# A change to a kernel

A Trainium2 kernel in raw Bass. Each change is traced through the code before it is run; then its result is given, and at the end why.

## The inputs

From the reference program:

~~~python
kernel_name = 'mk_cond_seq_d1_seqx_r2_b93546'
_drawn_inputs = setup_inputs
def setup_inputs(seed: int=0):
    np.random.seed(seed)
    _w = jnp.asarray
    def _rec_inputs():
        import jax
        import jax.numpy as jnp
        _rk = jax.random.key(seed)
        x = -1.528e-05 + 0.9999 * jax.random.normal(jax.random.fold_in(_rk, 1), (8, 512, 1024), jnp.float32)
        _lenS = 512 - jax.random.randint(jax.random.fold_in(_rk, 7), (8,), 0, max(1, 512 // 4) + 1, jnp.int32)
        _lenS2 = 512 - jax.random.randint(jax.random.fold_in(_rk, 8), (8,), 0, max(1, 512 // 4) + 1, jnp.int32)
        itok_B_1_2 = jax.random.randint(jax.random.fold_in(_rk, 11), (8,), 1, 3, jnp.int32)
        return (x, itok_B_1_2)
    x, itok_B_1_2 = _rec_inputs()
    def _L0_cond_setup():
        import jax, jax.numpy as jnp
        import numpy as np
        H = 1024
        K = 512
        R = 3
        B = 8
        S = 1024
        LN_EPS = 1e-05
        key = jax.random.key(seed)
        ks = jax.random.split(key, 8)
        sd_d = 1.0 / np.sqrt(H)
        sd_u = 1.0 / np.sqrt(K)
        return {'role': jax.random.randint(ks[0], (B,), 0, R), 'hidden_states': jax.random.normal(ks[1], (B, S, H), dtype=jnp.float32), 'W_down': jax.random.uniform(ks[2], (R, H, K), jnp.float32, -sd_d, sd_d), 'b_down': jax.random.uniform(ks[3], (R, K), jnp.float32, -sd_d, sd_d), 'W_up': jax.random.uniform(ks[4], (R, K, H), jnp.float32, -sd_u, sd_u), 'b_up': jax.random.uniform(ks[5], (R, H), jnp.float32, -sd_u, sd_u), 'gamma': jnp.ones((R, H), jnp.float32), 'beta': jnp.zeros((R, H), jnp.float32)}
    _L0_cond_all = _L0_cond_setup()
    _L0_cond_in = {k: v for k, v in _L0_cond_all.items() if k in ('W_down', 'b_down', 'W_up', 'b_up', 'gamma', 'beta')}
    del _L0_cond_all
    return {'x': x, 'itok_B_1_2': itok_B_1_2, 'L0_cond_W_down': _L0_cond_in['W_down'], 'L0_cond_b_down': _L0_cond_in['b_down'], 'L0_cond_W_up': _L0_cond_in['W_up'], 'L0_cond_b_up': _L0_cond_in['b_up'], 'L0_cond_gamma': _L0_cond_in['gamma'], 'L0_cond_beta': _L0_cond_in['beta']}
def setup_inputs(seed=0):
    import zlib
    import numpy as np
    out = dict(_drawn_inputs(seed))
    spreads = {'L0_cond_gamma': (1.0, 0.2), 'L0_cond_beta': (0.0, 0.1)}
    factors = {'L0_cond_b_down': 8.0}
    for name, (base, spread) in spreads.items():
        noise = np.random.default_rng([zlib.crc32(name.encode()), seed]).standard_normal(out[name].shape)
        drawn = base * np.exp(spread * noise) if base else spread * noise
        out[name] = jnp.asarray(drawn.astype(out[name].dtype))
    for name, factor in factors.items():
        out[name] = (out[name] * factor).astype(out[name].dtype)
    return out
~~~

## The kernel

This version passes the check below. Parts that the changes do not touch are left out, as marked.

~~~python
from contextlib import ExitStack
import concourse.bass as bass
from concourse import mybir
P = 128
LN_EPS = 1e-05
ALU = mybir.AluOpType
ACT = mybir.ActivationFunctionType
F32 = mybir.dt.float32
BF16 = mybir.dt.bfloat16
F32R = mybir.dt.float32r
I32 = mybir.dt.int32
def bass_role_adapter_layernorm(
    nc: bass.Bass,
    x: bass.AP,
    xT: bass.AP,
    roles: bass.AP,
    W_down: bass.AP,
    b_down_cols: bass.AP,
    W_up: bass.AP,
    b_up: bass.AP,
    gamma: bass.AP,
    beta: bass.AP,
    out: bass.AP,
):
    B, S, H = x.shape
    R, _, K = W_down.shape
    HC = H // P
    KC = K // P
    NT = S // P
    NLOAD = 4
    CPL = HC // NLOAD
    BANK = 512
    HALVES = H // BANK
    WARM_UP = 11
    EARLY = 2 * P
    assert KC == NLOAD and S == BANK and K == BANK and HALVES == 2 and NT == 4 and CPL == 2
    with ExitStack() as ctx:
        def sb(name, shape, dt):
            return ctx.enter_context(nc.sbuf_tensor(name, shape, dt))
        def sem(name):
            return ctx.enter_context(nc.semaphore(name))
        x_stage = sb("x_stage", [P, NLOAD, CPL * S], F32)
        wd_stage = sb("wd_stage", [P, NLOAD, CPL * K], F32)
        wu_stage = sb("wu_stage", [P, KC, H], F32)
        x_hi = sb("x_hi", [P, NLOAD, CPL * S], F32R)
        x_lo = sb("x_lo", [P, NLOAD, CPL * S], F32R)
        wd_hi = sb("wd_hi", [P, NLOAD, CPL * K], F32R)
        wd_lo = sb("wd_lo", [P, NLOAD, CPL * K], F32R)
        wu_hi = sb("wu_hi", [P, KC, H], F32R)
        wu_lo = sb("wu_lo", [P, KC, H], F32R)
        h_full = sb("h_full", [P, KC, S], F32)
        h_hi = sb("h_hi", [P, KC, S], F32R)
        h_lo = sb("h_lo", [P, KC, S], F32R)
        rows = sb("rows", [P, NT, H], F32)
        b_up_row = sb("b_up_row", [P, H], F32)
        gamma_row = sb("gamma_row", [P, H], F32)
        beta_row = sb("beta_row", [P, H], F32)
        b_down_all = sb("b_down_all", [P, R * KC], F32)
        roles_sb = sb("roles_sb", [1, B], I32)
        row_sum = sb("row_sum", [P, NT], F32)
        neg_mean = sb("neg_mean", [P, NT], F32)
        neg_mean_scaled = sb("neg_mean_scaled", [P, NT], F32)
        half_sums = sb("half_sums", [P, HALVES], F32)
        first_mean = sb("first_mean", [P, 2], F32)
        neg_shift = sb("neg_shift", [P, 1], F32)
        first_var_eps = sb("first_var_eps", [P, 1], F32)
        square_shift = sb("square_shift", [P, 1], F32)
        known_var = sb("known_var", [P, 1], F32)
        squares = sb("squares", [P, H], BF16)
        var = sb("var", [P, NT], F32)
        half_var = sb("half_var", [P, HALVES], F32)
        var_eps = sb("var_eps", [P, NT], F32)
        rstd = sb("rstd", [P, NT], F32)
        eps = sb("eps", [P, 1], F32)
        unused = sb("unused", [P, 1], F32)
        minus_half = sb("minus_half", [P, 1], F32)
        down_ps = ctx.enter_context(nc.psum_tensor("down_ps", [P, KC, BANK], F32))
        up_ps = ctx.enter_context(nc.psum_tensor("up_ps", [P, 2, H], F32))
        roles_landed = sem("roles_landed")
        b_down_landed = sem("b_down_landed")
        b_up_landed = sem("b_up_landed")
        gamma_landed = sem("gamma_landed")
        beta_landed = sem("beta_landed")
        x_landed = [sem(f"x_landed{i}") for i in range(NLOAD)]
        wd_landed = [sem(f"wd_landed{i}") for i in range(NLOAD)]
        first_x_landed = [sem(f"first_x_landed{i}") for i in range(NLOAD // 2)]
        first_wd_landed = [sem(f"first_wd_landed{i}") for i in range(NLOAD // 2)]
        early_wd_landed = sem("early_wd_landed")
        wu_landed = [sem(f"wu_landed{i}") for i in range(KC)]
        rows_landed = [sem(f"rows_landed{t}") for t in range(NT)]
        stored = [sem(f"stored{t}") for t in range(NT)]
        last_stored = sem("last_stored")
        x_hi_ready = sem("x_hi_ready")
        wd_hi_ready = sem("wd_hi_ready")
        first_x_hi = sem("first_x_hi")
        first_x_lo = sem("first_x_lo")
        early_wd_hi = sem("early_wd_hi")
        early_wd_lo = sem("early_wd_lo")
        first_wd_hi = sem("first_wd_hi")
        first_wd_lo = sem("first_wd_lo")
        wu_hi_ready = sem("wu_hi_ready")
        h_full_ready = sem("h_full_ready")
        h_hi_ready = sem("h_hi_ready")
        x_split = sem("x_split")
        wd_split = sem("wd_split")
        wu_split = sem("wu_split")
        h_split = sem("h_split")
        d_part_used = sem("d_part_used")
        down_ready = sem("down_ready")
        up_ready = sem("up_ready")
        last_half_ready = sem("last_half_ready")
        biased = sem("biased")
        summed = sem("summed")
        last_half_summed = sem("last_half_summed")
        first_mean_ready = sem("first_mean_ready")
        shift_ready = sem("shift_ready")
        recentred = sem("recentred")
        act_scaled = sem("act_scaled")
        pool_normed = sem("pool_normed")
        square_shift_ready = sem("square_shift_ready")
        known_var_ready = sem("known_var_ready")
        scaled_mean_ready = sem("scaled_mean_ready")
        mean_ready = sem("mean_ready")
        var_ready = sem("var_ready")
        half_var_ready = sem("half_var_ready")
        first_var_eps_ready = sem("first_var_eps_ready")
        constants_ready = sem("constants_ready")
        var_eps_ready = sem("var_eps_ready")
        rstd_ready = sem("rstd_ready")
        scaled = sem("scaled")
        normed = sem("normed")
        def x_src(batch):
            return xT[batch].rearrange("(n p c) s -> p n (c s)", n=NLOAD, c=CPL)
        def load_role(eng, batch):
            return eng.value_load(roles_sb[0:1, bass.ds(batch, 1)], min_val=0, max_val=R - 1)
        last_tile = up_ps[:, (NT - 1) % 2, :]
        FIRST_HALF, SECOND_HALF = slice(0, BANK), slice(BANK, H)
        PIECES = (FIRST_HALF, slice(BANK, BANK + BANK // 2))
        POOL_PIECE = slice(BANK + BANK // 2, H)
        centred = h_full[:, :, :].rearrange("p (t i) s -> p t (i s)", t=2)
        def is_first(batch):
            return isinstance(batch, int) and batch == 0
        def is_last(batch):
            return isinstance(batch, int) and batch == B - 1
        block = ctx.enter_context(nc.Block())
        @block.sync
        def _(sp):
            def wd_src(role):
                return W_down[role].rearrange("(n p c) k -> p n (c k)", n=NLOAD, c=CPL)
            def load_x_part(batch, i):
                sp.dma_start(x_stage[:, i, :], x_src(batch)[:, i, :]).then_inc(x_landed[i], 16)
            def load_wd_part(role, i):
                sp.dma_start(wd_stage[:, i, :], wd_src(role)[:, i, :]).then_inc(wd_landed[i], 16)
            def load_ahead(batch, role, i):
                sp.wait_ge(x_split, NLOAD * (batch - 1) + i + 1)
                load_x_part(batch, i)
                sp.wait_ge(wd_split, NLOAD * (batch - 1) + i + 1)
                load_wd_part(role, i)
            def load_wu_part(role, i):
                sp.dma_start(wu_stage[:, i, :], W_up[role, i * P:(i + 1) * P, :]).then_inc(wu_landed[i], 16)
            def load_rows(b, t):
                if not is_first(b):
                    sp.wait_ge(stored[t], 16 * b)
                sp.dma_start(rows[:, t, :], x[b, t * P:(t + 1) * P, :]).then_inc(rows_landed[t], 16)
            def load_role_row(row, param, role, landed):
                sp.dma_start(row[:, :], param[bass.ds(role, 1), :].partition_broadcast(P)).then_inc(landed, 16)
            def store_last(t):
                b = B - 1
                sp.wait_ge(normed, NT * b + t + 1)
                sp.dma_start(out[b, t * P:(t + 1) * P, :], rows[:, t, :]).then_inc(stored[t], 16)
            def load_first_rows(b):
                load_rows(b, 0)
                load_rows(b, 1)
            def steps(b):
                first, last = is_first(b), is_last(b)
                role = load_role(sp, b)
                if not first:
                    load_rows(b, 2)
                    sp.wait_ge(normed, NT * b)
                load_role_row(gamma_row, gamma, role, gamma_landed)
                load_role_row(beta_row, beta, role, beta_landed)
                if first:
                    load_rows(b, 2)
                load_rows(b, 3)
                if last:
                    return
                next_role = load_role(sp, b + 1)
                if first:
# ... lines 189 to 194 left out
                load_role_row(b_up_row, b_up, next_role, b_up_landed)
                if isinstance(b, int) and b + 2 == B:
                    load_first_rows(b + 1)
                    return
                role_after = load_role(sp, b + 2)
                load_ahead(b + 2, role_after, 0)
# ... lines 201 to 204 left out
            def load_first_x(i, c, landed):
                chunk = slice(c * S, (c + 1) * S)
                sp.dma_start(x_stage[:, i, chunk], x_src(0)[:, i, chunk]).then_inc(landed, 16)
            def load_first_wd(i, cols, landed):
                sp.dma_start(wd_stage[:, i, cols], wd_src(first_role)[:, i, cols]).then_inc(landed, 16)
            sp.dma_start(roles_sb[:, :], roles).then_inc(roles_landed, 16)
            sp.wait_ge(roles_landed, 16)
            first_role = nc.s_assert_within(sp.value_load(roles_sb[0:1, 0:1]), min_val=0, max_val=R - 1,
                                            skip_runtime_bounds_check_because="the value is checked on ScalarE")
            load_first_wd(0, slice(0, EARLY), early_wd_landed)
            load_first_wd(0, slice(EARLY, K), first_wd_landed[0])
# ... lines 216 to 230 left out
                steps(b)
            steps(B - 2)
            steps(B - 1)
            for t in range(NT - 1):
                store_last(t)
            for i, piece in enumerate(PIECES):
                sp.wait_ge(normed, NT * B + i)
                sp.dma_start(out[B - 1, (NT - 1) * P:NT * P, piece], rows[:, NT - 1, piece]).then_inc(last_stored, 16)
            for t in range(NT - 1):
                sp.wait_ge(stored[t], 16 * B)
            sp.wait_ge(stored[NT - 1], 16 * (B - 1))
            sp.wait_ge(last_stored, 16 * (len(PIECES) + 1))
        @block.tensor
        def _(pe):
            PASSES = ((wd_hi, x_hi), (wd_hi, x_lo), (wd_lo, x_hi))
            def down(n, c, kc, down_pass, start=False, stop=False):
                wd_part, x_part = PASSES[down_pass]
                return pe.matmul(down_ps[:, kc, :], wd_part[:, n, c * K + kc * P:c * K + (kc + 1) * P],
                                 x_part[:, n, c * S:(c + 1) * S], start=start, stop=stop)
            def up(t, kc, halves=range(HALVES)):
                for h_part, wu_part in ((h_hi, wu_hi), (h_hi, wu_lo), (h_lo, wu_hi)):
                    for i in halves:
                        half = slice(i * BANK, (i + 1) * BANK)
                        mm = pe.matmul(up_ps[:, t % 2, half], h_part[:, kc, t * P:(t + 1) * P], wu_part[:, kc, half],
                                       start=(kc == 0 and h_part is h_hi and wu_part is wu_hi),
                                       stop=(kc == KC - 1 and h_part is h_lo))
                return mm
            def first_chunk():
                pe.wait_ge(first_x_hi, 1)
                for kc in range(EARLY // P):
                    pe.wait_ge(early_wd_hi, kc + 1)
                    down(0, 0, kc, 0, start=True)
                    pe.wait_ge(first_x_lo, 1)
                    down(0, 0, kc, 1)
                pe.wait_ge(early_wd_lo, 1)
                for kc in range(EARLY // P):
                    down(0, 0, kc, 2)
                for down_pass in range(len(PASSES)):
                    if down_pass == 0:
                        pe.wait_ge(first_wd_hi, 1)
                    elif down_pass == 2:
                        pe.wait_ge(first_wd_lo, 1)
                    for kc in range(EARLY // P, KC):
                        down(0, 0, kc, down_pass, start=(down_pass == 0))
            def chunk(n, c):
                for down_pass in range(len(PASSES)):
                    if down_pass == 0:
                        pe.wait_ge(x_hi_ready if c else first_x_hi, n + 1)
                        pe.wait_ge(wd_hi_ready if c else first_wd_hi, n + 1)
                    elif down_pass == 1:
                        pe.wait_ge(x_split if c else first_x_lo, n + 1)
                    else:
                        pe.wait_ge(wd_split if c else first_wd_lo, n + 1)
                    for kc in range(KC):
                        mm = down(n, c, kc, down_pass)
                return mm
            def steps(b):
                first = is_first(b)
                if not first:
                    pe.wait_ge(h_split, KC * b)
                for n in range(NLOAD // 2):
                    parts = NLOAD * b + n + 1
                    if first:
                        if n == 0:
                            first_chunk()
                        else:
                            chunk(n, 0)
                        mm = chunk(n, 1)
                        mm.then_inc(d_part_used, 1)
                        continue
                    for down_pass in range(len(PASSES)):
                        if down_pass == 0:
                            pe.wait_ge(x_hi_ready, parts)
                            pe.wait_ge(wd_hi_ready, parts)
                        elif down_pass == 1:
                            pe.wait_ge(x_split, parts)
                        elif down_pass == 2:
                            pe.wait_ge(wd_split, parts)
                        for c in range(CPL):
                            for kc in range(KC):
                                mm = down(n, c, kc, down_pass, start=(n == 0 and down_pass == 0 and c == 0))
                    mm.then_inc(d_part_used, 1)
                if first:
                    pe.wait_ge(x_split, NLOAD - 1)
                    pe.wait_ge(wd_split, NLOAD - 1)
                    for kc in range(KC):
                        for c in range(CPL):
                            for down_pass in range(len(PASSES)):
                                down(NLOAD - 2, c, kc, down_pass)
                for kc in range(KC):
                    for n in range(NLOAD - 1 if first else NLOAD // 2, NLOAD):
                        if kc == 0:
                            pe.wait_ge(x_split, NLOAD * b + n + 1)
                            pe.wait_ge(wd_split, NLOAD * b + n + 1)
                        for c in range(CPL):
                            for down_pass in range(len(PASSES)):
                                mm = down(n, c, kc, down_pass,
                                          stop=(n == NLOAD - 1 and c == CPL - 1 and down_pass == len(PASSES) - 1))
                    mm.then_inc(down_ready, 1)
                for t in range(NT):
                    if t < 2:
                        if not first:
                            pe.wait_ge(summed, NT * b - 2 + t + 1)
                    else:
                        pe.wait_ge(summed, NT * b + t - 1)
                    if is_last(b) and t == NT - 1:
                        for i in range(HALVES):
                            for kc in range(KC):
                                mm = up(t, kc, [i])
                            mm.then_inc(last_half_ready, 1)
                        continue
                    for kc in range(KC):
                        if t == 0:
                            pe.wait_ge(wu_split, KC * b + kc + 1)
                            pe.wait_ge(h_split, KC * b + kc + 1)
                        mm = up(t, kc)
                    mm.then_inc(up_ready, 1)
            for _ in range(WARM_UP):
                pe.matmul(up_ps[:, 0, 0:BANK], nc.const_aps.tensor(1.0, [P, P], BF16),
                          nc.const_aps.tensor(1.0, [P, BANK], BF16), start=True, stop=True)
            steps(0)
            with pe.Fori(1, B - 1) as b:
                steps(b)
            steps(B - 1)
        @block.scalar
        def _(act):
            def round_x_part(batch, i):
                act.wait_ge(x_landed[i], 16 * (batch + 1))
                act.copy(x_hi[:, i, :], x_stage[:, i, :]).then_inc(x_hi_ready, 1)
            def round_wd_part(batch, i):
                act.wait_ge(wd_landed[i], 16 * (batch + 1))
                act.copy(wd_hi[:, i, :], wd_stage[:, i, :]).then_inc(wd_hi_ready, 1)
            def round_first(hi, stage, i, chunk, landed, ready):
                act.wait_ge(landed, 16)
                act.copy(hi[:, i, chunk], stage[:, i, chunk]).then_inc(ready, 1)
            def round_next_x(b, i):
                if i < NLOAD // 2:
                    act.wait_ge(d_part_used, (NLOAD // 2) * b + i + 1)
                else:
                    act.wait_ge(down_ready, KC * (b + 1))
                round_x_part(b + 1, i)
            def round_next_part(b, i):
                round_next_x(b, i)
                round_wd_part(b + 1, i)
            def round_wu(b, i):
                act.wait_ge(wu_landed[i], 16 * (b + 1))
                act.copy(wu_hi[:, i, :], wu_stage[:, i, :]).then_inc(wu_hi_ready, 1)
            def store(b, t):
                act.wait_ge(normed, NT * b + t + 1)
                act.dma_start(out[b, t * P:(t + 1) * P, :], rows[:, t, :]).then_inc(stored[t], 16)
            def gelu(b, kc, role):
                act.wait_ge(down_ready, KC * b + kc + 1)
                if not is_first(b):
                    act.wait_ge(normed, NT * b)
                bias = b_down_all[:, bass.ds(role * KC + kc, 1)]
                act.activation(h_full[:, kc, :], down_ps[:, kc, :], ACT.Gelu, bias=bias).then_inc(h_full_ready, 1)
                act.wait_ge(h_full_ready, KC * b + kc + 1)
                act.copy(h_hi[:, kc, :], h_full[:, kc, :]).then_inc(h_hi_ready, 1)
            def variance(b, t):
                tiles = NT * b + t + 1
                act.wait_ge(summed, tiles)
                act.mul(neg_mean_scaled[:, t:t + 1], row_sum[:, t:t + 1], -1.0 / H * H ** -0.5).then_inc(scaled_mean_ready, 1)
                act.mul(neg_mean[:, t:t + 1], row_sum[:, t:t + 1], -1.0 / H).then_inc(mean_ready, 1)
                act.wait_ge(scaled_mean_ready, tiles)
                act.activation(squares[:, :], rows[:, t, :], ACT.Square, bias=neg_mean_scaled[:, t:t + 1],
                               scale=H ** -0.5, accum_out=var[:, t:t + 1]).then_inc(var_ready, 1)
            def last_variance():
                second = slice(BANK, H)
                act.wait_ge(last_half_summed, 1)
                act.mul(first_mean[:, 0:1], half_sums[:, 0:1], -1.0 / BANK * H ** -0.5).then_inc(first_mean_ready, 1)
                act.mul(first_mean[:, 1:2], half_sums[:, 0:1], -1.0 / BANK).then_inc(first_mean_ready, 1)
                act.wait_ge(first_mean_ready, 1)
                act.activation(squares[:, 0:BANK], last_tile[:, 0:BANK], ACT.Square, bias=first_mean[:, 0:1],
                               scale=H ** -0.5, accum_out=half_var[:, 0:1]).then_inc(half_var_ready, 1)
                act.wait_ge(first_mean_ready, 2)
                act.activation(last_tile[:, FIRST_HALF], last_tile[:, FIRST_HALF], ACT.Identity,
                               bias=first_mean[:, 1:2]).then_inc(recentred, 1)
                act.wait_ge(last_half_summed, 2)
                act.activation(squares[:, second], last_tile[:, second], ACT.Square,
                               scale=H ** -0.5, accum_out=half_var[:, 1:2]).then_inc(half_var_ready, 1)
            def scale_last_columns():
                t = NT - 1
                act.wait_ge(scaled, NT * B + 1)
                act.wait_ge(rstd_ready, NT * B)
                act.mul(centred[:, t % 2, POOL_PIECE], last_tile[:, POOL_PIECE], rstd[:, t:t + 1]).then_inc(act_scaled, 1)
            def store_last_columns():
                t = NT - 1
                act.wait_ge(pool_normed, 1)
                act.dma_start(out[B - 1, t * P:NT * P, POOL_PIECE], rows[:, t, POOL_PIECE]).then_inc(last_stored, 16)
            def first_steps():
                role = load_role(act, 0)
                for i in range(KC):
                    round_wu(0, i)
                round_next_x(0, 0)
                gelu(0, 0, role)
                round_wd_part(1, 0)
                for kc in range(1, KC):
                    gelu(0, kc, role)
                round_next_part(0, 1)
                variance(0, 0)
                round_next_part(0, 2)
                variance(0, 1)
                store(0, 0)
                round_next_part(0, 3)
# ... lines 435 to 467 left out
            act.wait_ge(constants_ready, 2)
            act.activation(unused[:, :], eps[:, :], ACT.Gelu)
            round_first(x_hi, x_stage, 0, slice(0, S), first_x_landed[0], first_x_hi)
            round_first(wd_hi, wd_stage, 0, slice(0, P), early_wd_landed, early_wd_hi)
# ... lines 472 to 483 left out
            act.wait_ge(roles_landed, 16)
            act.wait_ge(b_down_landed, 16)
            first_steps()
            with act.Fori(1, B - 1) as b:
                steps(b)
            steps(B - 1)
            last_variance()
            scale_last_columns()
            store_last_columns()
        @block.gpsimd
        def _(pool):
            def inverse_deviation(b, t):
                pool.wait_ge(var_ready, NT * b + t + 1)
                pool.tensor_tensor(var_eps[:, t:t + 1], var[:, t:t + 1], eps[:, :], ALU.add).then_inc(var_eps_ready, 1)
                pool.wait_ge(var_eps_ready, NT * b + t + 1)
                pool.tensor_tensor(rstd[:, t:t + 1], var_eps[:, t:t + 1], minus_half[:, :],
                                   ALU.pow).then_inc(rstd_ready, 1)
            def last_inverse_deviation():
                t = NT - 1
                pool.wait_ge(half_var_ready, 1)
                pool.tensor_tensor(first_var_eps[:, :], half_var[:, 0:1], eps[:, :], ALU.add).then_inc(first_var_eps_ready, 1)
                pool.wait_ge(shift_ready, 1)
                pool.tensor_tensor(square_shift[:, :], neg_shift[:, :], neg_shift[:, :], ALU.mult).then_inc(square_shift_ready, 1)
                pool.wait_ge(square_shift_ready, 1)
                pool.wait_ge(first_var_eps_ready, 1)
                pool.tensor_tensor(known_var[:, :], first_var_eps[:, :], square_shift[:, :],
                                   ALU.subtract).then_inc(known_var_ready, 1)
                pool.wait_ge(known_var_ready, 1)
                pool.wait_ge(half_var_ready, 2)
                pool.tensor_tensor(var_eps[:, t:t + 1], half_var[:, 1:2], known_var[:, :], ALU.add).then_inc(var_eps_ready, 1)
                pool.wait_ge(var_eps_ready, NT * B)
                pool.tensor_tensor(rstd[:, t:t + 1], var_eps[:, t:t + 1], minus_half[:, :],
                                   ALU.pow).then_inc(rstd_ready, 1)
            def finish_last_columns():
                t = NT - 1
                pool.wait_ge(beta_landed, 16 * B)
                pool.wait_ge(act_scaled, 1)
                pool.tensor_tensor(rows[:, t, POOL_PIECE], centred[:, t % 2, POOL_PIECE], beta_row[:, POOL_PIECE],
                                   ALU.add).then_inc(pool_normed, 1)
            pool.memset(eps[:, :], LN_EPS).then_inc(constants_ready, 1)
            pool.memset(minus_half[:, :], -0.5).then_inc(constants_ready, 1)
            pool.wait_ge(constants_ready, 2)
            with pool.Fori(0, B - 1) as b:
                for t in range(NT):
                    inverse_deviation(b, t)
            for t in range(NT - 1):
                inverse_deviation(B - 1, t)
            last_inverse_deviation()
            finish_last_columns()
        @block.vector
        def _(dve):
            def split_x_part(batch, i):
                dve.wait_ge(x_hi_ready, NLOAD * batch + i + 1)
                dve.tensor_tensor(x_lo[:, i, :], x_stage[:, i, :], x_hi[:, i, :].bitcast(F32),
                                  ALU.subtract).then_inc(x_split, 1)
            def split_wd_part(batch, i):
                dve.wait_ge(wd_hi_ready, NLOAD * batch + i + 1)
                dve.tensor_tensor(wd_lo[:, i, :], wd_stage[:, i, :], wd_hi[:, i, :].bitcast(F32),
                                  ALU.subtract).then_inc(wd_split, 1)
            def split_first(lo, stage, hi, i, chunk, hi_ready, ready):
                dve.wait_ge(hi_ready, i + 1)
                dve.tensor_tensor(lo[:, i, chunk], stage[:, i, chunk], hi[:, i, chunk].bitcast(F32),
                                  ALU.subtract).then_inc(ready, 1)
            def split_first_part():
                split_first(x_lo, x_stage, x_hi, 0, slice(0, S), first_x_hi, first_x_lo)
                dve.wait_ge(early_wd_hi, 2)
                split_first(wd_lo, wd_stage, wd_hi, 0, slice(0, EARLY), early_wd_hi, early_wd_lo)
                split_first(wd_lo, wd_stage, wd_hi, 0, slice(EARLY, K), first_wd_hi, first_wd_lo)
                split_first(x_lo, x_stage, x_hi, 0, slice(S, CPL * S), x_hi_ready, x_split)
                split_first(wd_lo, wd_stage, wd_hi, 0, slice(K, CPL * K), wd_hi_ready, wd_split)
            def split_wu(b, i):
                dve.wait_ge(wu_hi_ready, KC * b + i + 1)
                dve.tensor_tensor(wu_lo[:, i, :], wu_stage[:, i, :], wu_hi[:, i, :].bitcast(F32),
                                  ALU.subtract).then_inc(wu_split, 1)
            def split_h(b, kc):
                dve.wait_ge(h_hi_ready, KC * b + kc + 1)
                dve.tensor_tensor(h_lo[:, kc, :], h_full[:, kc, :], h_hi[:, kc, :].bitcast(F32),
                                  ALU.subtract).then_inc(h_split, 1)
            def bias_tile(b, t):
                if t == 0:
                    dve.wait_ge(b_up_landed, 16 * (b + 1))
                dve.wait_ge(rows_landed[t], 16 * (b + 1))
                dve.tensor_tensor(rows[:, t, :], rows[:, t, :], b_up_row[:, :], ALU.add).then_inc(biased, 1)
            def sum_tile(b, t):
                dve.wait_ge(biased, NT * b + t + 1)
                dve.wait_ge(up_ready, NT * b + t + 1)
                dve.scalar_tensor_tensor(out=rows[:, t, :], in0=up_ps[:, t % 2, :], scalar=1.0,
                                         in1=rows[:, t, :], op0=ALU.mult, op1=ALU.add,
                                         accum_out=row_sum[:, t:t + 1]).then_inc(summed, 1)
            def sum_first_half():
                t, half = NT - 1, slice(0, BANK)
                dve.wait_ge(biased, NT * B)
                dve.wait_ge(last_half_ready, 1)
                dve.scalar_tensor_tensor(out=last_tile[:, half], in0=last_tile[:, half], scalar=1.0,
                                         in1=rows[:, t, half], op0=ALU.mult, op1=ALU.add,
                                         accum_out=half_sums[:, 0:1]).then_inc(last_half_summed, 1)
            def sum_second_half():
                t, half = NT - 1, slice(BANK, H)
                dve.wait_ge(first_mean_ready, 2)
                dve.wait_ge(last_half_ready, 2)
                dve.scalar_tensor_tensor(out=last_tile[:, half], in0=last_tile[:, half], scalar=first_mean[:, 1:2],
                                         in1=rows[:, t, half], op0=ALU.add, op1=ALU.add,
                                         accum_out=half_sums[:, 1:2]).then_inc(last_half_summed, 1)
            def last_norm():
                t = NT - 1
                dve.wait_ge(last_half_summed, 2)
                dve.tensor_scalar(neg_shift[:, :], half_sums[:, 1:2], -1.0 / H, None, ALU.mult).then_inc(shift_ready, 1)
                dve.wait_ge(shift_ready, 1)
                dve.wait_ge(recentred, 1)
                for i, half in enumerate((FIRST_HALF, SECOND_HALF)):
                    dve.wait_ge(half_var_ready, i + 1)
                    dve.scalar_tensor_tensor(out=last_tile[:, half], in0=last_tile[:, half], scalar=neg_shift[:, :],
                                             in1=gamma_row[:, half], op0=ALU.add, op1=ALU.mult).then_inc(scaled, 1)
                dve.wait_ge(rstd_ready, NT * B)
                for i, piece in enumerate(PIECES):
                    dve.wait_ge(scaled, NT * B + i)
                    if i == 1:
                        dve.wait_ge(act_scaled, 1)
                    dve.scalar_tensor_tensor(out=rows[:, t, piece], in0=last_tile[:, piece],
                                             scalar=rstd[:, t:t + 1], in1=beta_row[:, piece],
                                             op0=ALU.mult, op1=ALU.add).then_inc(normed, 1)
            def centre_tile(b, t):
                if t == 0:
                    dve.wait_ge(gamma_landed, 16 * (b + 1))
                dve.wait_ge(mean_ready, NT * b + t + 1)
                dve.scalar_tensor_tensor(out=centred[:, t % 2, :], in0=rows[:, t, :], scalar=neg_mean[:, t:t + 1],
                                         in1=gamma_row[:, :], op0=ALU.add, op1=ALU.mult).then_inc(scaled, 1)
            def finish_tile(b, t):
                if t == 0:
                    dve.wait_ge(beta_landed, 16 * (b + 1))
                dve.wait_ge(var_ready, NT * b + t + 1)
                dve.wait_ge(rstd_ready, NT * b + t + 1)
                dve.wait_ge(scaled, NT * b + t + 1)
                dve.scalar_tensor_tensor(out=rows[:, t, :], in0=centred[:, t % 2, :], scalar=rstd[:, t:t + 1],
                                         in1=beta_row[:, :], op0=ALU.mult, op1=ALU.add).then_inc(normed, 1)
            def first_steps():
                for i in range(KC):
                    split_wu(0, i)
                split_x_part(1, 0)
                split_h(0, 0)
                split_wd_part(1, 0)
                for kc in range(1, KC):
                    split_h(0, kc)
                bias_tile(0, 0)
                bias_tile(0, 1)
                sum_tile(0, 0)
                up_steps(0)
# ... lines 631 to 659 left out
            def steps(b):
                down_steps(b)
                split_x_part(b + 1, 0)
                split_wd_part(b + 1, 0)
                sum_tile(b, 0)
                up_steps(b)
            def last_steps():
                b = B - 1
                down_steps(b)
                bias_tile(b, 2)
                bias_tile(b, 3)
                for t in range(NT - 2):
                    sum_tile(b, t)
                    centre_tile(b, t)
                    finish_tile(b, t)
                sum_tile(b, NT - 2)
                centre_tile(b, NT - 2)
                sum_first_half()
                finish_tile(b, NT - 2)
                sum_second_half()
                last_norm()
            split_first_part()
            split_first(x_lo, x_stage, x_hi, 1, slice(0, S), first_x_hi, first_x_lo)
            split_first(wd_lo, wd_stage, wd_hi, 1, slice(0, K), first_wd_hi, first_wd_lo)
            split_first(x_lo, x_stage, x_hi, 1, slice(S, CPL * S), x_hi_ready, x_split)
            split_first(wd_lo, wd_stage, wd_hi, 1, slice(K, CPL * K), wd_hi_ready, wd_split)
            for i in range(2, NLOAD):
                split_x_part(0, i)
                split_wd_part(0, i)
            first_steps()
            with dve.Fori(1, B - 1) as b:
                steps(b)
            last_steps()
def kernel(**inputs):
    import numpy as np
    import concourse.bacc as bacc
    from concourse.bass_utils import run_bass_kernel_spmd
    x = np.ascontiguousarray(inputs["x"])
    roles = np.ascontiguousarray(inputs["itok_B_1_2"])
    b_down = np.ascontiguousarray(inputs["L0_cond_b_down"])
    R, K = b_down.shape
# ... lines 701 to 712 left out
    args = [nc.dram_tensor(name, a.shape, mybir.dt.from_np(a.dtype), kind="ExternalInput").ap()
            for name, a in arrays.items()]
    out = nc.dram_tensor("out", x.shape, mybir.dt.from_np(x.dtype), kind="ExternalOutput").ap()
    bass_role_adapter_layernorm(nc, *args, out)
    result = run_bass_kernel_spmd(nc, [arrays], core_ids=[0])
    return result.results[0]["out"]
~~~

## The check

Each version is built for the chip and then run in the instruction-level simulator with its race detector on. The run must end, and the outputs must be finite and agree with the reference within bounds. A version can fail by a data race, a semaphore race, a deadlock, NaN or inf, wrong values, a read of memory that it has not written, or a refusal by the build. The simulator fills memory that was never written with NaN and refuses most reads of bytes that still belong to an earlier tile. The race detector takes semaphore waits and drains, with what follows from them, as order. Queue order serves between TensorE's matmuls and transposes, except in the row-tile case below; on another engine it does not order a compute instruction's write after an earlier compute instruction's read, whatever the distance. It also counts as data races, when nothing orders them, two engines on one PSUM bank and 32-partition quadrant, reads included; two matmuls from different row tiles of one tiling mode into one bank and quadrant; and two Pool instructions in which different Q7 cores both read or both write the same 16 partitions, the cores being counted from each operand's start partition. A wait on an engine's compute instruction covers its earlier compute instructions. Most reads of SBUF or PSUM bytes last written under another tensor's name are refused, padding included.

## Change 1, to the kernel above

~~~diff
--- before.py
+++ after.py
@@ -60,15 +60,16 @@
         row_sum = sb("row_sum", [P, NT], F32)
         neg_mean = sb("neg_mean", [P, NT], F32)
         neg_mean_scaled = sb("neg_mean_scaled", [P, NT], F32)
-        half_sums = sb("half_sums", [P, HALVES], F32)
+        part_sums = sb("part_sums", [P, 3], F32)
         first_mean = sb("first_mean", [P, 2], F32)
         neg_shift = sb("neg_shift", [P, 1], F32)
         first_var_eps = sb("first_var_eps", [P, 1], F32)
+        two_var_eps = sb("two_var_eps", [P, 1], F32)
         square_shift = sb("square_shift", [P, 1], F32)
         known_var = sb("known_var", [P, 1], F32)
         squares = sb("squares", [P, H], BF16)
         var = sb("var", [P, NT], F32)
-        half_var = sb("half_var", [P, HALVES], F32)
+        part_var = sb("part_var", [P, 3], F32)
         var_eps = sb("var_eps", [P, NT], F32)
         rstd = sb("rstd", [P, NT], F32)
         eps = sb("eps", [P, 1], F32)
@@ -108,10 +109,10 @@
         d_part_used = sem("d_part_used")
         down_ready = sem("down_ready")
         up_ready = sem("up_ready")
-        last_half_ready = sem("last_half_ready")
+        last_part_ready = sem("last_part_ready")
         biased = sem("biased")
         summed = sem("summed")
-        last_half_summed = sem("last_half_summed")
+        last_part_summed = sem("last_part_summed")
         first_mean_ready = sem("first_mean_ready")
         shift_ready = sem("shift_ready")
         recentred = sem("recentred")
@@ -122,8 +123,9 @@
         scaled_mean_ready = sem("scaled_mean_ready")
         mean_ready = sem("mean_ready")
         var_ready = sem("var_ready")
-        half_var_ready = sem("half_var_ready")
+        part_var_ready = sem("part_var_ready")
         first_var_eps_ready = sem("first_var_eps_ready")
+        two_var_eps_ready = sem("two_var_eps_ready")
         constants_ready = sem("constants_ready")
         var_eps_ready = sem("var_eps_ready")
         rstd_ready = sem("rstd_ready")
@@ -137,6 +139,8 @@
         FIRST_HALF, SECOND_HALF = slice(0, BANK), slice(BANK, H)
         PIECES = (FIRST_HALF, slice(BANK, BANK + BANK // 2))
         POOL_PIECE = slice(BANK + BANK // 2, H)
+        LAST_PARTS = (FIRST_HALF, PIECES[1], POOL_PIECE)
+        LAST_BANKS = (last_tile[:, FIRST_HALF], last_tile[:, PIECES[1]], down_ps[:, 0, 0:BANK // 2])
         centred = h_full[:, :, :].rearrange("p (t i) s -> p t (i s)", t=2)
         def is_first(batch):
             return isinstance(batch, int) and batch == 0
@@ -247,13 +251,19 @@
                 wd_part, x_part = PASSES[down_pass]
                 return pe.matmul(down_ps[:, kc, :], wd_part[:, n, c * K + kc * P:c * K + (kc + 1) * P],
                                  x_part[:, n, c * S:(c + 1) * S], start=start, stop=stop)
-            def up(t, kc, halves=range(HALVES)):
+            def up(t, kc):
                 for h_part, wu_part in ((h_hi, wu_hi), (h_hi, wu_lo), (h_lo, wu_hi)):
-                    for i in halves:
+                    for i in range(HALVES):
                         half = slice(i * BANK, (i + 1) * BANK)
                         mm = pe.matmul(up_ps[:, t % 2, half], h_part[:, kc, t * P:(t + 1) * P], wu_part[:, kc, half],
                                        start=(kc == 0 and h_part is h_hi and wu_part is wu_hi),
                                        stop=(kc == KC - 1 and h_part is h_lo))
+                return mm
+            def up_last(kc, part, bank):
+                for h_part, wu_part in ((h_hi, wu_hi), (h_hi, wu_lo), (h_lo, wu_hi)):
+                    mm = pe.matmul(bank, h_part[:, kc, (NT - 1) * P:NT * P], wu_part[:, kc, part],
+                                   start=(kc == 0 and h_part is h_hi and wu_part is wu_hi),
+                                   stop=(kc == KC - 1 and h_part is h_lo))
                 return mm
             def first_chunk():
                 pe.wait_ge(first_x_hi, 1)
@@ -334,10 +344,10 @@
                     else:
                         pe.wait_ge(summed, NT * b + t - 1)
                     if is_last(b) and t == NT - 1:
-                        for i in range(HALVES):
+                        for part, bank in zip(LAST_PARTS, LAST_BANKS):
                             for kc in range(KC):
-                                mm = up(t, kc, [i])
-                            mm.then_inc(last_half_ready, 1)
+                                mm = up_last(kc, part, bank)
+                            mm.then_inc(last_part_ready, 1)
                         continue
                     for kc in range(KC):
                         if t == 0:
@@ -395,19 +405,20 @@
                 act.activation(squares[:, :], rows[:, t, :], ACT.Square, bias=neg_mean_scaled[:, t:t + 1],
                                scale=H ** -0.5, accum_out=var[:, t:t + 1]).then_inc(var_ready, 1)
             def last_variance():
-                second = slice(BANK, H)
-                act.wait_ge(last_half_summed, 1)
-                act.mul(first_mean[:, 0:1], half_sums[:, 0:1], -1.0 / BANK * H ** -0.5).then_inc(first_mean_ready, 1)
-                act.mul(first_mean[:, 1:2], half_sums[:, 0:1], -1.0 / BANK).then_inc(first_mean_ready, 1)
+                act.wait_ge(last_part_summed, 1)
+                act.mul(first_mean[:, 0:1], part_sums[:, 0:1], -1.0 / BANK * H ** -0.5).then_inc(first_mean_ready, 1)
+                act.mul(first_mean[:, 1:2], part_sums[:, 0:1], -1.0 / BANK).then_inc(first_mean_ready, 1)
                 act.wait_ge(first_mean_ready, 1)
                 act.activation(squares[:, 0:BANK], last_tile[:, 0:BANK], ACT.Square, bias=first_mean[:, 0:1],
-                               scale=H ** -0.5, accum_out=half_var[:, 0:1]).then_inc(half_var_ready, 1)
+                               scale=H ** -0.5, accum_out=part_var[:, 0:1]).then_inc(part_var_ready, 1)
                 act.wait_ge(first_mean_ready, 2)
                 act.activation(last_tile[:, FIRST_HALF], last_tile[:, FIRST_HALF], ACT.Identity,
                                bias=first_mean[:, 1:2]).then_inc(recentred, 1)
-                act.wait_ge(last_half_summed, 2)
-                act.activation(squares[:, second], last_tile[:, second], ACT.Square,
-                               scale=H ** -0.5, accum_out=half_var[:, 1:2]).then_inc(half_var_ready, 1)
+                for i in (1, 2):
+                    part = LAST_PARTS[i]
+                    act.wait_ge(last_part_summed, i + 1)
+                    act.activation(squares[:, part], last_tile[:, part], ACT.Square,
+                                   scale=H ** -0.5, accum_out=part_var[:, i:i + 1]).then_inc(part_var_ready, 1)
             def scale_last_columns():
                 t = NT - 1
                 act.wait_ge(scaled, NT * B + 1)
@@ -500,17 +511,20 @@
                                    ALU.pow).then_inc(rstd_ready, 1)
             def last_inverse_deviation():
                 t = NT - 1
-                pool.wait_ge(half_var_ready, 1)
-                pool.tensor_tensor(first_var_eps[:, :], half_var[:, 0:1], eps[:, :], ALU.add).then_inc(first_var_eps_ready, 1)
+                pool.wait_ge(part_var_ready, 1)
+                pool.tensor_tensor(first_var_eps[:, :], part_var[:, 0:1], eps[:, :], ALU.add).then_inc(first_var_eps_ready, 1)
+                pool.wait_ge(first_var_eps_ready, 1)
+                pool.wait_ge(part_var_ready, 2)
+                pool.tensor_tensor(two_var_eps[:, :], part_var[:, 1:2], first_var_eps[:, :], ALU.add).then_inc(two_var_eps_ready, 1)
                 pool.wait_ge(shift_ready, 1)
                 pool.tensor_tensor(square_shift[:, :], neg_shift[:, :], neg_shift[:, :], ALU.mult).then_inc(square_shift_ready, 1)
                 pool.wait_ge(square_shift_ready, 1)
-                pool.wait_ge(first_var_eps_ready, 1)
-                pool.tensor_tensor(known_var[:, :], first_var_eps[:, :], square_shift[:, :],
+                pool.wait_ge(two_var_eps_ready, 1)
+                pool.tensor_tensor(known_var[:, :], two_var_eps[:, :], square_shift[:, :],
                                    ALU.subtract).then_inc(known_var_ready, 1)
                 pool.wait_ge(known_var_ready, 1)
-                pool.wait_ge(half_var_ready, 2)
-                pool.tensor_tensor(var_eps[:, t:t + 1], half_var[:, 1:2], known_var[:, :], ALU.add).then_inc(var_eps_ready, 1)
+                pool.wait_ge(part_var_ready, 3)
+                pool.tensor_tensor(var_eps[:, t:t + 1], part_var[:, 2:3], known_var[:, :], ALU.add).then_inc(var_eps_ready, 1)
                 pool.wait_ge(var_eps_ready, NT * B)
                 pool.tensor_tensor(rstd[:, t:t + 1], var_eps[:, t:t + 1], minus_half[:, :],
                                    ALU.pow).then_inc(rstd_ready, 1)
@@ -573,25 +587,26 @@
             def sum_first_half():
                 t, half = NT - 1, slice(0, BANK)
                 dve.wait_ge(biased, NT * B)
-                dve.wait_ge(last_half_ready, 1)
+                dve.wait_ge(last_part_ready, 1)
                 dve.scalar_tensor_tensor(out=last_tile[:, half], in0=last_tile[:, half], scalar=1.0,
                                          in1=rows[:, t, half], op0=ALU.mult, op1=ALU.add,
-                                         accum_out=half_sums[:, 0:1]).then_inc(last_half_summed, 1)
-            def sum_second_half():
-                t, half = NT - 1, slice(BANK, H)
+                                         accum_out=part_sums[:, 0:1]).then_inc(last_part_summed, 1)
+            def sum_part(i):
+                t, part = NT - 1, LAST_PARTS[i]
                 dve.wait_ge(first_mean_ready, 2)
-                dve.wait_ge(last_half_ready, 2)
-                dve.scalar_tensor_tensor(out=last_tile[:, half], in0=last_tile[:, half], scalar=first_mean[:, 1:2],
-                                         in1=rows[:, t, half], op0=ALU.add, op1=ALU.add,
-                                         accum_out=half_sums[:, 1:2]).then_inc(last_half_summed, 1)
+                dve.wait_ge(last_part_ready, i + 1)
+                dve.scalar_tensor_tensor(out=last_tile[:, part], in0=LAST_BANKS[i], scalar=first_mean[:, 1:2],
+                                         in1=rows[:, t, part], op0=ALU.add, op1=ALU.add,
+                                         accum_out=part_sums[:, i:i + 1]).then_inc(last_part_summed, 1)
             def last_norm():
                 t = NT - 1
-                dve.wait_ge(last_half_summed, 2)
-                dve.tensor_scalar(neg_shift[:, :], half_sums[:, 1:2], -1.0 / H, None, ALU.mult).then_inc(shift_ready, 1)
+                dve.wait_ge(last_part_summed, 3)
+                dve.tensor_scalar(neg_shift[:, :], part_sums[:, 2:3], part_sums[:, 1:2], -1.0 / H,
+                                  ALU.add, ALU.mult).then_inc(shift_ready, 1)
                 dve.wait_ge(shift_ready, 1)
                 dve.wait_ge(recentred, 1)
                 for i, half in enumerate((FIRST_HALF, SECOND_HALF)):
-                    dve.wait_ge(half_var_ready, i + 1)
+                    dve.wait_ge(part_var_ready, 3 if i else 1)
                     dve.scalar_tensor_tensor(out=last_tile[:, half], in0=last_tile[:, half], scalar=neg_shift[:, :],
                                              in1=gamma_row[:, half], op0=ALU.add, op1=ALU.mult).then_inc(scaled, 1)
                 dve.wait_ge(rstd_ready, NT * B)
@@ -676,7 +691,8 @@
                 centre_tile(b, NT - 2)
                 sum_first_half()
                 finish_tile(b, NT - 2)
-                sum_second_half()
+                sum_part(1)
+                sum_part(2)
                 last_norm()
             split_first_part()
             split_first(x_lo, x_stage, x_hi, 1, slice(0, S), first_x_hi, first_x_lo)
~~~

### Trace

1. The hunks in order.
- SBUF: `half_sums` becomes `part_sums` [P,3], `half_var` becomes `part_var` [P,3], and `two_var_eps` [P,1] is new.
- Semaphores: `last_half_ready`, `last_half_summed` and `half_var_ready` are renamed to `last_part_*` and `part_var_ready`. `two_var_eps_ready` is new.
- Names: `LAST_PARTS` is columns 0:512, 512:768 and 768:1024. `LAST_BANKS` is two slices of `last_tile` plus `down_ps[:, 0, 0:256]`.
- TensorE: `up` loses its `halves` argument. `up_last` writes one part into one bank view. The last tile now runs three groups.
- ScalarE: `last_variance` squares three parts instead of two.
- GpSimd: `last_inverse_deviation` gains one add through `two_var_eps`.
- VectorE: `sum_part(i)` replaces `sum_second_half`. `last_norm` adds two sums and waits for `part_var_ready` 3. `last_steps` calls `sum_part(1)` and `sum_part(2)`.

2. Space. The large tensors per partition are three stages of 16 KiB (48), six split buffers of 16 KiB (96), three h buffers of 8 KiB (24), `rows` 16, three row buffers 12 and `squares` 2. That is 198 KiB plus small columns, against about 208 KiB usable. The growth is a few columns, so there is room. One more semaphore fits.

3. PSUM layout. `down_ps` is [P,4,512] F32, four banks; call them D0 to D3. `up_ps` is [P,2,1024], four banks; call them U0 to U3. `last_tile` is `up_ps[:, 1, :]` because (4-1)%2 = 1, so it covers U2 (columns 0:512) and U3 (columns 512:1024). `PIECES[1]` and `POOL_PIECE` both lie in U3, at bytes 0:1024 and 1024:2048 of that bank. The third matmul group goes to D0.

4. TensorE groups. For part 0, kc runs 0 to 3 with three passes; `start` is true only at kc 0 with `h_hi` and `wu_hi`, and `stop` at kc 3 with `h_lo`. N is 512. Part 1 has N 256 into U3, and part 2 has N 256 into D0. `rhs` is `wu_part[:, kc, part]`, also 256 columns, so shapes match. Each group has a bank to itself, so no `start` clears another open group's bits. `last_part_ready` goes to 1, 2, 3.

5. Does the write to D0 run over a pending read of `down_ps`? The last readers are `gelu(B-1, kc)` on ScalarE. TensorE passed `pe.wait_ge(h_split, KC * b + kc + 1)` for all kc at t = 0. That increment follows `h_hi_ready`, which follows `h_full_ready`, which the gelu activation raises. The D0 write is ordered after the gelu reads.

6. Do the U2 and U3 writes for t = 3 come after tile 1's read? `pe.wait_ge(summed, NT * b + t - 1)` is 4b+2, so tile 1 was summed. ScalarE and VectorE read tiles 0 to 2 afterwards from `rows`, not PSUM. That closes the reuse.

7. `sum_first_half` waits `last_part_ready` 1 and works in U2. TensorE is then writing U3 or D0. The banks differ, which is fine.

8. `sum_part(1)`: waits `first_mean_ready` 2 and `last_part_ready` 2, reads and writes U3 columns 512:768, and raises `last_part_summed` to 2. TensorE's third group is in D0, so no conflict there. ScalarE may be recentring U2 meanwhile, another bank.

9. `sum_part(2)`: waits `first_mean_ready` 2 and `last_part_ready` 3. It reads `in0=LAST_BANKS[2]`, in D0, and writes `out=last_tile[:, part]`, columns 768:1024, which is U3. It has one PSUM tensor input; `in1` is `rows` in SBUF and the output is F32, so the operands are legal. The last writer of these columns before ScalarE's third square is this instruction, and that square waits `last_part_summed` 3, so there is no stale operand.

10. Who else is in U3 at that time? ScalarE's loop at i = 1 waits `last_part_summed` 2, then runs `act.activation(squares[:, part], last_tile[:, part], ACT.Square,` reading U3 columns 512:768. Its wait is met as soon as `sum_part(1)` completes. VectorE proceeds to `sum_part(2)` at once if the third group is done. Is anything ordering the two? VectorE would have to wait on `part_var_ready` 2, but `sum_part(2)` waits only `first_mean_ready` 2 and `last_part_ready` 3.

11. Could one of those waits imply it? `first_mean_ready` 2 is raised by the second `act.mul`, before either square. `last_part_ready` 3 comes from TensorE, which waits on nothing from ScalarE after `summed`. In the reverse direction ScalarE waits `last_part_summed` 2, which `sum_part(1)` raises, not 3. So neither access is ordered with the other.

12. All 128 partitions are involved on both sides, so every quadrant of U3 is shared. The columns are disjoint, but the Trainium skill's PSUM page says two engines in one bank and quadrant collide even at disjoint columns, and that guarding should be by bank × quadrant. The check counts this as a data race, reads included. The timing also invites overlap: the third group takes 12 matmuls of 256 columns, while the square at i = 1 may be delayed behind the U2 square and the recentring activation.

13. Did the earlier version avoid this? Its second half was a single VectorE write of U3 followed by ScalarE's square after `last_half_summed` 2, so U3 had one engine at a time. Its other U3 sharing, `scale_last_columns`, is guarded by `dve.wait_ge(act_scaled, 1)` before piece 1. Splitting the half removed the order that single instruction gave.

14. Remaining places. In `last_norm`, the U2 step waits `recentred` 1 and `part_var_ready` 1. The U3 step waits `part_var_ready` 3, thus after all squares; `scaled` then ends at NT*B + 1 as before (NT*B - 1 centre tiles plus 2). ScalarE's wait `NT * B + 1` is met.

15. `neg_shift` is (`part_sums` column 2 + column 1) × -1/H. The first half, centred on its own mean, sums to about zero, so the algebra holds. `last_part_summed` 3 covers both columns.

16. GpSimd: first_var_eps, then two_var_eps after `part_var_ready` 2, then square_shift, known_var, and `part_var_ready` 3. Variance is the sum of three mean squares plus eps minus shift squared, which is correct. VectorE raises `shift_ready` without waiting for GpSimd, so no cycle appears. `var_eps_ready` still reaches NT*B.

17. The left-out lines hold load loops and earlier steps. None can add a wait between `sum_part(1)` and `sum_part(2)`, which are printed back to back, nor inside the printed `last_variance`.

18. Weighing: values, shapes and semaphore counts hold. The one fault is in U3, where ScalarE's read of columns 512:768 and VectorE's write of columns 768:1024 have no order in either direction. A detector that works from waits should report it whatever the schedule. The forecast is a data race on a PSUM bank.

Verdict before the run: it fails with a data race (chance of passing: 4 in 100).

### Result

The version failed with a data race.

~~~text
PsumBankConflict: PSUM bank conflict (core 0): Activation READ(up_ps) and the earlier DVE WRITE(up_ps) both use PSUM bank 7, partitions 0-31, and nothing orders them: the earlier instruction is DVE instruction #261 and engine Activation is only synchronized with DVE instructions through #260.
Prior Instruction I-1977 : DVE TensorScalarPtr wait:S[last_part_ready]>=3 out=[dt.float32@up_ps_set+1792:[[2048, 128], [1, 256]], dt.float32@part_sums_set+2:[[3, 128], [1, 1]]] in=[dt.float32@down_ps_set:[[2048, 128], [1, 256]], dt.float32@first_mean_set+1:[[2, 128], [1, 1]], dt.float32@rows_set+3840:[[4096, 128], [1, 256]]] op0=AluOpType.add reverse0=False op1=AluOpType.add reverse1=False apply_transpose=False is_tensor_scalar_addr=False is_scalar_tensor_tensor=True is_tensor_tensor_scan=False negate_second_output=False  update:S[last_part_summed]++1
Current Instruction I-1617 : ACT Activation wait:S[last_part_summed]>=2 out=[dt.bfloat16@squares_set+512:[[1024, 128], [1, 256]], dt.float32@part_var_set+1:[[3, 128], [1, 1]]] in=[dt.float32@up_ps_set+1536:[[2048, 128], [1, 256]], 0, 0.03125, 0] func=ActivationFunctionType.Square  update:S[part_var_ready]++1
~~~

## Trying a fix

Steps 10 to 12 found it. Bank 7 is U3: DVE #261 is `sum_part(2)`, writing from `up_ps` offset 1792, and Activation I-1617 reads from 1536. Its `last_part_summed` wait of 2 reaches only #260, so the write must wait for `part_var_ready` 2.

~~~diff
--- before.py
+++ after.py
@@ -596,4 +596,6 @@
                 dve.wait_ge(first_mean_ready, 2)
                 dve.wait_ge(last_part_ready, i + 1)
+                if i == 2:
+                    dve.wait_ge(part_var_ready, 2)
                 dve.scalar_tensor_tensor(out=last_tile[:, part], in0=LAST_BANKS[i], scalar=first_mean[:, 1:2],
                                          in1=rows[:, t, part], op0=ALU.add, op1=ALU.add,
~~~

The second square raises `part_var_ready` to 2, so its read of U3 ends before `sum_part(2)` writes. That square needs only `last_part_summed` 2, which `sum_part(1)` gives, so no cycle forms. The third increment follows `last_part_summed` 3 and is ordered after the new wait. Values, counts and space stay as they were. Later U3 accesses wait for `part_var_ready` 3 or `act_scaled`. The remaining risk is a fault the first one hid. Chance of passing: 94 in 100.

The patched version passed the check.

The run confirms that the wait for `part_var_ready` 2 cures the fault and leaves no second one that the check reports; it was not run on a chip. TensorE's third group keeps its own bank. Given up is the overlap of `sum_part(2)` with the square at i = 1 and the ScalarE work queued before it. The forecast's "Later U3 accesses wait for `part_var_ready` 3 or `act_scaled`" is false: the third square waits for `last_part_summed` 3. Its "must wait for `part_var_ready` 2" is too strong: a wait for `last_part_summed` 3 before the square at i = 1 would order the pair too, the other way round.

## Why change 1 failed

The deciding rule, in the check and on the PSUM page of the Trainium skill, is that two engines on one bank and 32-partition quadrant need an order, even at disjoint columns.

A chip would be at risk too. By the skill page, accesses that overlap in time raise `PSUM_COLLISION` and mostly spoil the read, while a write that collided only with a read landed intact. Whether these two overlap on a chip is not run.

The kernel before the change summed the whole second half in one VectorE instruction before the square, so the pair did not exist.

The trace in hindsight. Steps 10 to 12 decided it, and they hold. Step 13 gives the true protection in the earlier kernel. Step 16's "without waiting for GpSimd" holds of `last_norm` up to `shift_ready` only: the earlier `finish_tile(b, NT - 2)` waits for `rstd_ready`. GpSimd raises that count before `last_inverse_deviation`, so there is still no cycle.

The recount agrees on 198 KiB of large tensors, 12 matmuls of 256 columns in the third group, and `scaled` ending at NT*B + 1 (31 centre tiles plus 2). Step 17 rests on printed lines for the pair itself.

The patched version keeps the third matmul group in the `down_ps` bank and the three-part variance chain. Its pass supports steps 5, 15 and 16; steps 15 and 16 the failing run alone does not settle.

To carry over. When one instruction over a PSUM bank is split so that another engine can start on the first piece, check that the second piece's output, as well as its input, lies in a different bank or 32-partition quadrant from the other engine's access, or that a wait orders the two.
